# A change to a kernel

A Trainium2 kernel in raw Bass. Each change is traced through the code before it is run; then its result is given, and at the end why.

## The inputs

From the reference program:

~~~python
kernel_name = 'mk_xattn_ffn_d1_seqx_r2_c568e7'
~~~

The reference program's inputs, by name, type and shape:

~~~text
x: float32 [8, 512, 512]
ctx_1024: float32 [8, 512, 512]
L0_xattn_Wq: float32 [512, 512]
L0_xattn_bq: float32 [512]
L0_xattn_Wk: float32 [512, 512]
L0_xattn_bk: float32 [512]
L0_xattn_Wv: float32 [512, 512]
L0_xattn_bv: float32 [512]
L0_xattn_Wo: float32 [512, 512]
L0_xattn_bo: float32 [512]
L0_ffn_w_gate: float32 [1536, 512]
L0_ffn_w_up: float32 [1536, 512]
L0_ffn_w_down: float32 [512, 1536]
~~~

## The kernel

This version passes the check below. Parts that the changes do not touch are left out, as marked.

~~~python
from contextlib import ExitStack
import concourse.bass as bass
import numpy as np
from concourse import mybir
from concourse.alu_op_type import AluOpType as ALU
F32, F16, BF16 = mybir.dt.float32, mybir.dt.float16, mybir.dt.bfloat16
I16, U16 = mybir.dt.int16, mybir.dt.uint16
ACT = mybir.ActivationFunctionType
AXX = mybir.AxisListType.X
P = 128
B, S, E = 8, 512, 512
H, D = 16, 32
I = 1536
C = E // P
ST = S // P
HG = P // D
IC = I // P
BLOCK = 32
EPS = 1e-5
TINY = 1e-12
QMAX_W, QMAX_A = 7.0, 32767.0
X_UP = 16.0
W_UP = 256.0
QK_UP = 8.0
PROJ_DOWN = 1.0 / (X_UP * W_UP)
M_DOWN = 64.0
EXP_SCALE = 1.0 / (float(np.sqrt(D)) * QK_UP * QK_UP)
MASKED = -float(2.0 ** 100)
ROLE_Q = ("hi", "lo", "hi")
ROLE_K = ("hi", "hi", "lo")
KROWS = 3 * D
MROWS = KROWS + 2
PAIRS_LOOPED = 2
class Count:
    def __init__(self, sem):
        self.sem, self.n, self.turn, self.growth = sem, 0, None, 0
    def value(self, back=0):
        assert self.turn is None or self.n > back
        return self.n - back if self.turn is None else self.turn * self.growth + (self.n - back)
    def up(self, k=1):
        self.n += k
        return self.value()
    def enter(self, turn, growth):
        self.turn, self.growth, self.entered = turn, growth, self.n
    def leave(self, turns):
        assert self.n - self.entered == self.growth, (self.sem, self.n - self.entered, self.growth)
        self.turn, self.n = None, self.n + (turns - 1) * self.growth
def wait(eng, count_or_sem, value=None, past=None):
    sem = count_or_sem.sem if isinstance(count_or_sem, Count) else count_or_sem
    if value is None:
        value = count_or_sem.value()
    if not isinstance(value, int) or value > 0:
        eng.wait_ge(sem, value)
        if past and not isinstance(value, int):
            eng.sem_inc(past, 1)
class Batch:
    def __init__(self, c, turn=None):
        self.c, self.turn, self.par = c, turn, c % 2
    def index(self):
        return self.c if self.turn is None else self.turn * 2 + self.c
    def step(self, k):
        return Batch(self.c + k, self.turn)
def weight_stage(nc, wf, attn_w, wf_parts, wa_parts):
    N = IC // 2
    NB = 2 * 512 // BLOCK
    with ExitStack() as ctx:
        def sb(n, s, d):
            return ctx.enter_context(nc.sbuf_tensor("w_" + n, s, d))
# ... lines 69 to 77 left out
        bank = [ctx.enter_context(nc.psum_tensor(f"w_bank{k}", [P, 2, 512], F32)) for k in range(2)]
        def sem(n):
            return ctx.enter_context(nc.semaphore("w_" + n))
# ... lines 81 to 84 left out
        s_hi = sem("hi")
# ... lines 86 to 90 left out
        with nc.Block() as block:
            @block.sync
            def _(sp):
                def load(k, n):
                    sp.dma_start(raw[k][:], wf[n].rearrange("k p c -> p k c")).then_inc(s_in[k], 16)
                def store(k, n):
                    sp.wait_ge(s_lo, n + 1)
                    sp.dma_start(wf_parts[n].rearrange("k p a c -> p k a c"), parts[k][:]).then_inc(s_out[k], 16)
# ... lines 99 to 120 left out
            def _(pool):
                pool.memset(ident[:], 0.0).then_inc(s_id, 1)
                pool.wait_ge(s_id, 1)
                pool.affine_select(out=ident[:], in_=ident[:], compare_op=ALU.not_equal, fill=1.0, base=0,
                                   pattern=[[-1, P]], channel_multiplier=1).then_inc(s_id, 1)
            @block.scalar
            def _(act):
                for m in range(4):
                    act.wait_ge(s_ain[m % 2], 16 * (m // 2 + 1))
                    if m >= 2:
                        act.wait_ge(s_aout[m % 2], 16)
                    act.activation(ap[m % 2][:, 0], aw[m % 2][:], ACT.Copy, scale=W_UP).then_inc(s_ahi, 1)
                def pair(k, n, first):
                    act.wait_ge(s_t, n + 1)
                    if not first:
                        act.wait_ge(s_out[k], n * 8 - k * 8)
                    act.activation(parts[k][:, :, 0], bank[k][:], ACT.Copy, scale=W_UP).then_inc(s_hi, 1)
                pair(0, 0, True)
                pair(1, 1, True)
# ... lines 140 to 143 left out
            def _(dve):
# ... lines 145 to 164 left out
                def low(k, n):
                    dve.wait_ge(s_hi, n + 1)
                    dve.scalar_tensor_tensor(parts[k][:, :, 1], bank[k][:], W_UP, parts[k][:, :, 0],
                                             ALU.mult, ALU.subtract).then_inc(s_lo, 1)
# ... lines 169 to 180 left out
                def pair(k, n, first):
                    pe.wait_ge(s_q, n * 5 + 5)
                    if not first:
                        pe.wait_ge(s_lo, n - 1)
                    for t in range(2):
                        for c in range(C):
                            cols = slice(c * P, (c + 1) * P)
                            last = pe.transpose(bank[k][:, t, cols], deq[k][:, t, cols], ident[:])
                    last.then_inc(s_t, 1)
# ... lines 190 to 194 left out
def attention_stage(nc, x, ctxT, wa_parts, biases, rope, x1, xn2T, peak):
    with ExitStack() as ctx:
        def sb(n, s, d):
            return ctx.enter_context(nc.sbuf_tensor("a_" + n, s, d))
        def sem(n):
            return ctx.enter_context(nc.semaphore("a_" + n))
        W = {m: sb("W" + m, [P, 2, C, E], F16) for m in "qkvo"}
# ... lines 202 to 205 left out
        ct = sb("ct", [P, C, S], F32)
        sum1 = [ct[:, k] for k in range(2)]
        resid = [ct[:, 2 + k] for k in range(2)]
        xp = sb("xp", [P, 2, C, S], F16)
        cp = sb("cp", [P, 2, C, S], F16)
        tmp = sb("tmp", [P, 4, S], F32)
# ... lines 212 to 230 left out
        def ps(n, d=F32):
            return ctx.enter_context(nc.psum_tensor("a_" + n, [P, 512], d))
        proj = [ps(f"proj{k}") for k in range(2)]
# ... lines 234 to 245 left out
        s_evac = sem("proj_evac")
# ... lines 247 to 249 left out
        s_hi, s_lo = sem("hi"), sem("lo")
# ... lines 251 to 255 left out
        s_pv, s_pvread, s_norm = sem("pv"), sem("pv_read"), sem("norm")
# ... lines 257 to 265 left out
            s_norm: 16, s_aohi: 8, s_aolo: 8, s_res[0]: 64, s_res[1]: 64, s_resb: 8, s_x1: 8, s_ln2: 16, s_rstd2: 16,
            s_xn2: 8, s_peak: 10, s_x1out[0]: 64, s_x1out[1]: 64, s_xn2out: 32,
        }
        def run(eng, counts, turn):
            turn(Batch(-2), False, False)
            turn(Batch(-1), False, True)
            turn(Batch(0), False, True)
            turn(Batch(1), True, True)
            with eng.Fori(0, PAIRS_LOOPED) as i:
                for c in counts:
                    c.enter(i, growth[c.sem])
                turn(Batch(2, i), True, True)
                turn(Batch(3, i), True, True)
            for c in counts:
                c.leave(PAIRS_LOOPED)
            turn(Batch(6), True, True)
            turn(Batch(7), True, False)
            turn(Batch(8), True, False)
        def order(b, has_prev, has_next):
            here, n, p, nn = 0 <= b.c < B, b.step(1), b.step(-1), b.step(2)
            has_next_but_one = b.turn is not None or b.c + 2 < B
            def both(g, i):
                return ("exp", b, g, i), ("scores", b, g + 1, i)
            for step in (
                ("x", n),
                *both(0, 0), *both(0, 1), ("out", p, 0), *both(0, 2), *both(0, 3), *both(0, 4),
                ("out", p, 1), ("rows", b, 1), ("pv", b, 0), ("out", p, 2), ("ao_norm", b, 0),
                *both(1, 0), *both(1, 1), ("out", p, 3), ("out_end", p), *both(1, 2), ("ao_parts", b, 0),
                ("k", n, 0), *both(1, 3), *both(1, 4),
                ("k", n, 1), ("rows", b, 2), ("pv", b, 1), ("k", n, 2), ("ao_norm", b, 1),
                *both(2, 0), *both(2, 1), ("k", n, 3), *both(2, 2), ("k_end", n), *both(2, 3),
                ("ao_parts", b, 1), ("xn2", p), ("load", nn), *both(2, 4),
                ("q", n, 0), ("rows", b, 3), ("pv", b, 2), ("q", n, 1), ("ao_norm", b, 2),
                ("exp", b, 3, 0), ("exp", b, 3, 1), ("q", n, 2), ("exp", b, 3, 2), ("exp", b, 3, 3), ("q", n, 3),
                ("exp", b, 3, 4), ("q_end", n), ("ao_parts", b, 2),
                ("pv", b, 3), ("v", n, 0), ("v", n, 1), ("ao_norm", b, 3), ("norm_x", nn), ("v", n, 2),
                ("scores", n, 0, 0), ("scores", n, 0, 1), ("ao_parts", b, 3), ("v", n, 3), ("c_high", nn),
                *(("scores", n, 0, i) for i in range(2, 5)), ("rows", n, 0), ("c_low", nn),
            ):
                if (step[1] is b and here or step[1] is n and has_next or step[1] is p and has_prev
                        or step[1] is nn and has_next_but_one):
                    yield step
        def heads_blocks(pair, transposed):
            a, z = 2 * pair, 2 * pair + 1
            if transposed:
                return [[(a, 0, 0)], [(a, 1, 0), (a, 3, 384)], [(z, 0, 0)], [(z, 1, 0), (z, 3, 384)],
                        [(a, 2, 0), (z, 2, 256)]]
            return [[(a, 3, 0)], [(a, 2, 0), (a, 0, 384)], [(z, 3, 0)], [(z, 2, 0), (z, 0, 384)],
                    [(a, 1, 0), (z, 1, 256)]]
        def two_units(i, transposed):
            return [(u, heads_blocks(u // 5, transposed)[u % 5]) for u in (2 * i, 2 * i + 1)]
        def stack(sp, dst, src, roles, s):
            for j in range(HG):
                for r, role in enumerate(roles):
                    sp.dma_start(dst[r * D:(r + 1) * D, :, j, :],
                                 src[j * D:(j + 1) * D, 0 if role == "hi" else 1, :, :]).then_inc(s, 16)
        s_past = {e: sem(f"past_{e}") for e in ("sp", "pool", "dve", "act")}
        with nc.Block() as block:
            @block.sync
            def _(sp):
                def sp_wait(*what):
                    wait(sp, *what, past=s_past["sp"])
# ... lines 328 to 338 left out
                def load_resid(t, st):
                    sp_wait(x1c)
                    sp.dma_start(resid[st % 2], x[t.index(), st * P:(st + 1) * P, :]).then_inc(s_res[st % 2], 16)
                def turn(b, has_prev, has_next):
                    for kind, t, *arg in order(b, has_prev, has_next):
                        if kind == "load":
# ... lines 345 to 349 left out
                            sp_wait(clo)
                            sp.dma_start(ct[:], ctxT[t.index()].rearrange("(c p) t -> p c t", p=P)).then_inc(s_c, 16)
                        elif kind == "c_low":
                            clo.up()
# ... lines 354 to 386 left out
                        elif kind == "xn2":
                            full.up(ST)
                            sp_wait(s_evac, evac.up(ST))
                            sp.dma_start(xn2T[t.index()], ct[:]).then_inc(s_xn2out, 16)
                            xn2out.up(16)
                run(sp, counts, turn)
# ... lines 393 to 396 left out
            def _(pool):
                def pool_wait(*what):
                    wait(pool, *what, past=s_past["pool"])
# ... lines 400 to 419 left out
                def resid_bias(st):
                    pool_wait(s_res[st % 2], res[st % 2].up(16))
                    pool.tensor_tensor(resid[st % 2], resid[st % 2], b_o[:], ALU.add).then_inc(s_resb, 1)
                def turn(b, has_prev, has_next):
                    for kind, t, *arg in order(b, has_prev, has_next):
# ... lines 425 to 432 left out
                        elif kind in "kq":
                            eo = arg[0]
                            pool_wait(s_rot, rotc.up())
                            pool.tensor_tensor(rot[:, eo % 2], rot[:, eo % 2], sin[:], ALU.mult).then_inc(s_mul, 1)
                        elif kind == "out":
                            if arg[0] == 0:
# ... lines 439 to 451 left out
            @block.scalar
            def _(act):
                full, lo, xn2c, clo = (Count(s) for s in (s_full, s_lo, s_xn2, s_clo))
                tfull, pv, c_in, summ, norm, aolo = (Count(s) for s in (s_tfull, s_pv, s_c, s_sum, s_norm, s_aolo))
                kst, qst = Count(s_kst), Count(s_qst)
                x1out, xn2out = [Count(s) for s in s_x1out], Count(s_xn2out)
                counts = [full, lo, xn2c, clo, tfull, pv, c_in, summ, norm, aolo, kst, qst, *x1out, xn2out]
                act.wait_ge(s_w, 160)
                act.wait_ge(s_dc, 4)
                def high(item):
                    wait(act, s_sum, summ.up())
                    act.activation(qkp[:, 0, item], tmp[:, item], ACT.Copy).then_inc(s_hi, 1)
                def turn(b, has_prev, has_next):
                    for kind, t, *arg in order(b, has_prev, has_next):
                        if kind == "c_high":
                            wait(act, s_c, c_in.up(16))
                            wait(act, full)
                            act.activation(cp[:, 0], ct[:], ACT.Copy, scale=X_UP).then_inc(s_chi, 1)
                        elif kind == "c_low":
                            clo.up()
                        elif kind == "x":
                            for ec in range(C):
                                wait(act, s_full, full.up())
                                wait(act, s_lo, lo.value(3))
                                act.activation(xp[:, 0, ec], proj[ec % 2][:], ACT.Copy, scale=X_UP).then_inc(s_hi, 1)
                                act.activation(tmp[:, ec], proj[ec % 2][:], ACT.Copy, scale=X_UP).then_inc(s_evac, 1)
                                lo.up()
                        elif kind in "kq":
                            bias = b_k if kind == "k" else b_q
                            for eo in arg:
                                wait(act, s_full, full.up())
                                wait(act, s_lo, lo.value(3))
                                act.activation(tmp[:, eo], proj[eo % 2][:], ACT.Identity, bias=bias[:, eo:eo + 1],
                                               scale=PROJ_DOWN * QK_UP).then_inc(s_evac, 1)
                                lo.up()
                                if eo == 2:
                                    wait(act, qst if kind == "k" else kst)
                                if eo >= 2:
                                    high(eo - 2)
                        elif kind in ("k_end", "q_end"):
                            high(2)
                            high(3)
                            (kst if kind == "k_end" else qst).up(192)
                        elif kind == "v":
                            for tb in arg:
                                wait(act, s_full, full.up())
                                act.activation(v[:, tb], proj[tb % 2][:], ACT.Copy, scale=PROJ_DOWN * X_UP).then_inc(s_evac, 1)
                        elif kind == "exp":
                            for u, _ in two_units(arg[1], True):
                                wait(act, s_tfull, tfull.up())
                                if u == 0:
                                    wait(act, pv)
                                act.activation(pt[:, u], sct[u % 2][:], ACT.Exp, scale=EXP_SCALE).then_inc(s_exp, 1)
                        elif kind == "pv":
                            wait(act, s_pv, pv.up())
                            wait(act, aolo)
                            act.activation(att[:], ps_o[:], ACT.Copy).then_inc(s_pvread, 1)
                            act.activation(rden[:], ps_d[:], ACT.Copy).then_inc(s_pvread, 1)
                        elif kind == "ao_parts":
                            g = arg[0]
                            wait(act, s_norm, norm.up(2))
                            act.activation(aop[t.par][:, 0, g], att[:], ACT.Identity,
                                           bias=b_v[:, g:g + 1]).then_inc(s_aohi, 1)
                            aolo.up()
                        elif kind == "out":
                            for st in arg:
                                wait(act, s_full, full.up())
                                wait(act, clo)
                                if st == 0:
                                    wait(act, xn2out)
                                wait(act, x1out[st % 2])
                                if st >= 2:
                                    wait(act, s_xn2, xn2c.value(1))
                                act.activation(sum1[st % 2], proj[st % 2][:], ACT.Copy,
                                               scale=PROJ_DOWN).then_inc(s_evac, 1)
                                x1out[st % 2].up(16)
                                xn2c.up()
                        elif kind == "xn2":
                            for st in range(ST):
                                wait(act, s_full, full.up())
                                for c in x1out:
                                    wait(act, c)
                                act.activation(ct[:, st], proj[st % 2][:], ACT.Copy).then_inc(s_evac, 1)
                            xn2out.up(16)
                run(act, counts, turn)
            @block.vector
            def _(dve):
                x_in, rstdc, ln, xn = Count(s_x), Count(s_rstd), Count(s_ln), Count(s_xn)
                hi, evac, mul, summ, rotc = Count(s_hi), Count(s_evac), Count(s_mul), Count(s_sum), Count(s_rot)
                chi, lo, sfull, sread, mc, minn = (Count(s) for s in (s_chi, s_lo, s_sfull, s_sread, s_m, s_min))
                pvr, norm, aohi, resb = Count(s_pvread), Count(s_norm), Count(s_aohi), Count(s_resb)
                cosc, aolo = Count(s_cos), Count(s_aolo)
                x1c, ln2, rstd2c, xn2c, pk = Count(s_x1), Count(s_ln2), Count(s_rstd2), Count(s_xn2), Count(s_peak)
                counts = [x_in, rstdc, ln, xn, hi, evac, mul, summ, rotc, chi, lo, sfull, sread, mc, minn,
                          pvr, norm, aohi, resb, x1c, ln2, rstd2c, xn2c, pk, aolo, cosc]
                dve.memset(peak[:], 0.0).then_inc(s_dc, 1)
                for k in range(2):
                    dve.memset(ks[k][KROWS:P, :, :, :], M_DOWN)
                dve.wait_ge(s_w, 160)
                for t, up in ((b_q, QK_UP), (b_k, QK_UP), (b_v, X_UP)):
                    dve.tensor_scalar(t[:], t[:], up, None, ALU.mult).then_inc(s_dc, 1)
                def rotate(item):
                    wait(dve, s_evac, evac.up())
                    wait(dve, summ, past=s_past["dve"])
                    dve.stream_shuffle(rot[:, item % 2], tmp[:, item % 4],
                                       [(d + D // 2) % D for d in range(D)]).then_inc(s_rot, 1)
                    rotc.up()
                    wait(dve, s_rot, rotc.value())
                    dve.tensor_tensor(tmp[:, item % 4], tmp[:, item % 4], cos[:], ALU.mult).then_inc(s_cos, 1)
                def rope_sum(item):
                    wait(dve, s_cos, cosc.up())
                    wait(dve, s_mul, mul.up())
                    dve.tensor_tensor(tmp[:, item % 4], tmp[:, item % 4], rot[:, item % 2], ALU.add).then_inc(s_sum, 1)
                    summ.up()
                def low(item, dst):
                    wait(dve, s_hi, hi.up())
                    dve.tensor_tensor(dst[:, 1, item % 4], tmp[:, item % 4], dst[:, 0, item % 4],
                                      ALU.subtract).then_inc(s_lo, 1)
                    lo.up()
                def norm_x1(st):
                    wait(dve, s_rstd2, rstd2c.up(2))
                    dve.tensor_scalar(xt[:, st], sum1[st % 2], mv2[:, st, 0:1], rstd2[:, st:st + 1],
                                      ALU.subtract, ALU.mult).then_inc(s_xn2, 1)
                    xn2c.up()
                def top_x1(st):
                    wait(dve, s_xn2, xn2c.value())
                    wait(dve, s_peak, pk.value())
                    dve.tensor_reduce(peak_b[:, st:st + 1], xt[:, st], AXX, ALU.max,
                                      apply_absolute_value=True).then_inc(s_peak, 1)
                    pk.up()
                def turn(b, has_prev, has_next):
                    for kind, t, *arg in order(b, has_prev, has_next):
# ... lines 584 to 662 left out
                        elif kind == "out":
                            for st in arg:
                                wait(dve, s_evac, evac.up())
                                wait(dve, s_resb, resb.up())
                                dve.tensor_tensor(sum1[st % 2], sum1[st % 2], resid[st % 2], ALU.add).then_inc(s_x1, 1)
                                wait(dve, s_x1, x1c.up())
                                wait(dve, xn2c)
                                dve.bn_stats(stats2[:, st], sum1[st % 2]).then_inc(s_ln2, 1)
                                wait(dve, s_ln2, ln2.up(), past=s_past["dve"])
                                dve.bn_aggr(mv2[:, st], stats2[:, st]).then_inc(s_ln2, 1)
# ... lines 673 to 684 left out
            def _(pe):
# ... lines 686 to 691 left out
                def next_bank():
                    evac.up()
                    wait(pe, s_evac, evac.value(2))
                    return proj[(evac.n - 1) % 2]
                def product(bank, left, right):
                    n = 0
                    for c in range(C):
                        for a, z in ((0, 0), (0, 1), (1, 0)):
                            last = pe.matmul(bank[:], left(a, c), right(z, c), start=n == 0, stop=n == 3 * C - 1)
                            n += 1
                    last.then_inc(s_full, 1)
                def turn(b, has_prev, has_next):
                    for kind, t, *arg in order(b, has_prev, has_next):
# ... lines 705 to 755 left out
                        elif kind == "exp":
# ... lines 757 to 759 left out
                            for _, blocks in two_units(i, True):
                                exp.up()
                                wait(pe, s_exp, exp.value(2))
                                bank = sct[(exp.n - 1) % 2]
                                for j, tb, col in blocks:
# ... lines 765 to 770 left out
                        elif kind == "pv":
                            g = arg[0]
                            wait(pe, exp)
                            wait(pe, pvr)
                            where = {}
# ... lines 776 to 806 left out
T = B
PIECES = 3
CH = IC // PIECES
CW = PIECES * S
RING = 6
RMAX = bass.bass_isa.ReduceOp.max
(X_MAX, X_S, X_INV, X_UNIT, G_MAX, G_S, G_INV, U_MAX, U_S, U_INV, F_MAX, F_UNIT, F_S, F_INV,
 O_MAX, O_UNIT, O_S, O_MUL, TOP, TMP, N_SCALARS) = range(21)
def tiles_in_pairs(eng, counts, growth, turn):
    turn(0, False)
    with eng.Fori(0, T // 2 - 2) as i:
        for c in counts:
            c.enter(i, growth[c.sem])
        turn(i * 2 + 2, False)
    for c in counts:
        c.leave(T // 2 - 2)
    turn(T - 2, True)
def three_pass_product(pe, bank, chunks, left, right):
    n = 0
    for c in range(chunks):
        for a, z in ((0, 0), (0, 1), (1, 0)):
            last = pe.matmul(bank, left(a, c), right(z, c), start=n == 0, stop=n == 3 * chunks - 1)
            n += 1
    return last
class Scalars:
    def __init__(self, dve, table, sem):
        self.dve, self.table, self.sem, self.n = dve, table, sem, 0
    def col(self, k):
        return self.table[:, k:k + 1]
    def after(self, ins):
        ins.then_inc(self.sem, 1)
        self.n += 1
        self.dve.wait_ge(self.sem, self.n)
    def quantisation(self, top, unit, scale, inverse):
        dve, col = self.dve, self.col
        if unit is None:
            self.after(dve.tensor_scalar(col(scale), col(top), 1.0 / QMAX_A, TINY, ALU.mult, ALU.max))
            self.after(dve.reciprocal(col(inverse), col(scale)))
            return
        self.after(dve.tensor_scalar(col(TMP), col(top), col(unit), 1.0 / QMAX_A, ALU.mult, ALU.mult))
        self.after(dve.tensor_scalar(col(scale), col(TMP), TINY, None, ALU.max))
        self.after(dve.reciprocal(col(TMP), col(scale)))
        self.after(dve.tensor_tensor(col(inverse), col(TMP), col(unit), ALU.mult))
def gate_stage(nc, wf, wf_parts, xn2T, x_int, g_raw, table, peak_x, peak_g, w_next):
    NB = 2 * 512 // BLOCK
    W_AT, W_DONE = (0, 3, 6), (2, 5, 8)
    with ExitStack() as ctx:
        def sb(n, s, d):
            return ctx.enter_context(nc.sbuf_tensor("g_" + n, s, d))
        def sem(n):
            return ctx.enter_context(nc.semaphore("g_" + n))
# ... lines 858 to 860 left out
        xp = [sb(f"xp{k}", [P, 2, C, S], F16) for k in range(2)]
        stage = [sb(f"stage{k}", [P, PIECES, S], F32) for k in range(2)]
        top = sb("top", [P, 2 * CH], F32)
        bank = [ctx.enter_context(nc.psum_tensor(f"g_bank{k}", [P, S], F32)) for k in range(RING)]
# ... lines 865 to 869 left out
        wbank = ctx.enter_context(nc.psum_tensor("g_wbank", [P, 2, 512], F32))
# ... lines 871 to 876 left out
        s_int, s_hi, s_lo = sem("int"), sem("hi"), sem("lo")
        s_full, s_evac, s_top, s_peak = sem("full"), sem("evac"), sem("top"), sem("peak")
# ... lines 879 to 883 left out
        with nc.Block() as block:
            @block.sync
            def _(sp):
                def sp_wait(*what):
                    wait(sp, *what, past=s_past["sp"])
                ints, lo, evac, wq = Count(s_int), Count(s_lo), Count(s_evac), Count(s_wq)
                def load_weights(j, tile):
                    for k in range(2):
                        sp.dma_start(wraw[j][:, k], wf[tile + k]).then_inc(s_wraw[j], 16)
                def load(k, t):
                    sp_wait(s_int, ints.value(1))
                    ints.up()
                    sp.dma_start(xn[k][:], xn2T[t]).then_inc(s_x[k], 16)
# ... lines 897 to 904 left out
                def store_parts(k, t):
                    sp_wait(s_lo, lo.up())
                    sp.dma_start(x_int[t], xp[k][:]).then_inc(s_xst[k], 16)
                def turn(t, last):
                    for k in range(2):
# ... lines 910 to 930 left out
            def _(pool):
                pool.memset(ident[:], 0.0).then_inc(s_id, 1)
                pool.wait_ge(s_id, 1)
                pool.affine_select(out=ident[:], in_=ident[:], compare_op=ALU.not_equal, fill=1.0, base=0,
                                   pattern=[[-1, P]], channel_multiplier=1).then_inc(s_id, 1)
                pool.wait_ge(s_ready, 1)
                pool.partition_all_reduce(table[:, X_MAX:X_MAX + 1], table[:, TOP:TOP + 1], P, RMAX).then_inc(s_max, 1)
            @block.scalar
            def _(act):
                ints, full, xst, st, tops = (Count(s_int), Count(s_full), [Count(s) for s in s_xst],
                                             [Count(s) for s in s_st], Count(s_top))
                def high(k):
                    wait(act, s_int, ints.up())
                    wait(act, full)
                    wait(act, xst[k])
                    xst[k].up(16)
                    act.activation(xp[k][:, 0], xi[k][:], ACT.Copy).then_inc(s_hi, 1)
                wt = Count(s_wt)
                def weights_high(t, j):
                    wait(act, s_wt, wt.up(), past=s_past["act"])
                    for k in range(2):
                        act.activation(w_next[:, t * 3 + (2 * j + k), 0].rearrange("p c n -> p (c n)"), wbank[:, k],
                                       ACT.Copy, scale=W_UP).then_inc(s_whi, 1)
                def turn(t, last):
                    for k in range(2):
                        for c in range(CH):
# ... lines 957 to 964 left out
                            for j in range(PIECES):
                                wait(act, s_full, full.up())
                                act.activation(stage[c % 2][:, j], bank[(c * PIECES + j) % RING][:],
                                               ACT.Copy).then_inc(s_evac, 1)
                    weights_high(t, 2)
                high(0)
                tiles_in_pairs(act, [ints, full, *xst, *st, tops, wt], growth, turn)
            @block.vector
            def _(dve):
# ... lines 974 to 981 left out
                def integers(k):
                    wait(dve, s_x[k], x[k].up(16))
                    wait(dve, s_lo, lo.value(1))
                    dve.tensor_scalar(xi[k][:].rearrange("p c (s n) -> p c s n", s=ST),
                                      xn[k][:].rearrange("p s (c n) -> p c s n", c=C),
                                      sc.col(X_INV), None, ALU.mult).then_inc(s_int, 1)
                    wait(dve, s_hi, hi.up())
                    dve.tensor_tensor(xp[k][:, 1], xi[k][:], xp[k][:, 0], ALU.subtract).then_inc(s_lo, 1)
                    lo.up()
                wq, wraw_in, whi, wlo = Count(s_wq), [Count(s) for s in s_wraw], Count(s_whi), Count(s_wlo)
# ... lines 992 to 1008 left out
                def weights_low(t, j):
                    wait(dve, s_whi, whi.up(2))
                    for k in range(2):
                        hi_part, lo_part = (w_next[:, t * 3 + (2 * j + k), a].rearrange("p c n -> p (c n)") for a in range(2))
                        dve.scalar_tensor_tensor(lo_part, wbank[:, k], W_UP, hi_part,
                                                 ALU.mult, ALU.subtract).then_inc(s_wlo, 1)
                    wlo.up(2)
# ... lines 1016 to 1038 left out
            def _(pe):
                lo, evac, wq, wlo = Count(s_lo), Count(s_evac), Count(s_wq), Count(s_wlo)
                pe.wait_ge(s_id, 2)
                def transpose_weights(j):
                    wait(pe, s_wq, wq.up(5))
                    wait(pe, wlo)
                    wlo.up(2)
                    for k in range(2):
                        for c in range(C):
                            cols = slice(c * P, (c + 1) * P)
                            last = pe.transpose(wbank[:, k, cols], wdeq[j][:, k, cols], ident[:])
                    last.then_inc(s_wt, 1)
                def turn(t, last):
                    for k in range(2):
                        wait(pe, s_lo, lo.up())
                        for ic in range(IC):
# ... lines 1055 to 1060 left out
                            three_pass_product(pe, bank[ic % RING][:], C, lambda a, c: w[:, ic, a, c],
                                               lambda z, c: xp[k][:, z, c]).then_inc(s_full, 1)
                    transpose_weights(2)
                tiles_in_pairs(pe, [lo, evac, wq, wlo], growth, turn)
def up_stage(nc, x_int, g_raw, u_raw, table, peak_g, peak_u, peak_f, gq, w):
    with ExitStack() as ctx:
        def sb(n, s, d):
            return ctx.enter_context(nc.sbuf_tensor("u_" + n, s, d))
        def sem(n):
            return ctx.enter_context(nc.semaphore("u_" + n))
        xp = [sb(f"xp{k}", [P, 2, C, S], F16) for k in range(2)]
# ... lines 1072 to 1076 left out
        bank = [ctx.enter_context(nc.psum_tensor(f"u_bank{k}", [P, S], F32)) for k in range(RING)]
# ... lines 1078 to 1081 left out
        s_full, s_evac, s_top, s_peak = sem("full"), sem("evac"), sem("top"), sem("peak")
# ... lines 1083 to 1087 left out
        with nc.Block() as block:
            @block.sync
            def _(sp):
                def sp_wait(*what):
                    wait(sp, *what, past=s_past["sp"])
                evac, gqc = Count(s_evac), Count(s_gq)
                def load_gate(t, c):
                    sp_wait(s_gq, gqc.value(1))
                    gqc.up()
                    sp.dma_start(raw[c % 2][:], g_raw[t, c]).then_inc(s_g[c % 2], 16)
                def turn(t, last):
                    for k in range(2):
                        for c in range(CH):
                            sp_wait(s_evac, evac.up(PIECES))
                            sp.dma_start(u_raw[t + k, c], stage[c % 2][:].rearrange("p a n -> p (a n)")
                                         ).then_inc(s_st[c % 2], 16)
                            if c == 0 and not (last and k):
                                sp.dma_start(xp[1 - k][:], x_int[t + k + 1]).then_inc(s_x[1 - k], 16)
                            if not (last and k and c + 2 >= CH):
                                load_gate(t + k + (c + 2) // CH, (c + 2) % CH)
                sp.dma_start(xp[0][:], x_int[0]).then_inc(s_x[0], 16)
                load_gate(0, 0)
                load_gate(0, 1)
# ... lines 1111 to 1114 left out
            def _(pool):
                pool.wait_ge(s_ready, 1)
                pool.partition_all_reduce(table[:, G_MAX:G_MAX + 1], table[:, TOP:TOP + 1], P, RMAX).then_inc(s_max, 1)
            @block.scalar
            def _(act):
# ... lines 1120 to 1122 left out
                def turn(t, last):
                    for k in range(2):
                        for c in range(CH):
# ... lines 1126 to 1131 left out
                            act.activation(ints, raw[c % 2][:], ACT.Copy,
                                           scale=table[:, G_INV:G_INV + 1]).then_inc(s_gq, 1)
                            for j in range(PIECES):
                                wait(act, s_full, full.up())
                                act.activation(stage[c % 2][:, j], bank[(c * PIECES + j) % RING][:],
                                               ACT.Copy).then_inc(s_evac, 1)
                            wait(act, s_gq, gqc.up())
                            wait(act, s_ftop, ftop.value(1), past=s_past["act"])
                            ftop.up()
                            act.activation(sig[c % 2][:], ints, ACT.Sigmoid,
                                           scale=table[:, G_S:G_S + 1]).then_inc(s_sig, 1)
                tiles_in_pairs(act, [full, tops, ftop, gqc, *st, *g], growth, turn)
            @block.vector
# ... lines 1145 to 1179 left out
            def _(pe):
                x, evac = [Count(s) for s in s_x], Count(s_evac)
                def turn(t, last):
                    for k in range(2):
                        wait(pe, s_x[k], x[k].up(16))
                        for ic in range(IC):
                            evac.up()
                            wait(pe, s_evac, evac.value(RING))
                            three_pass_product(pe, bank[ic % RING][:], C, lambda a, c: w[:, ic, a, c],
                                               lambda z, c: xp[k][:, z, c]).then_inc(s_full, 1)
                tiles_in_pairs(pe, [*x, evac], growth, turn)
def peak_stage(nc, u_raw, table, peak_u, peak_f, peak_o, gq):
    with ExitStack() as ctx:
        def sb(n, s, d):
            return ctx.enter_context(nc.sbuf_tensor("p_" + n, s, d))
        def sem(n):
            return ctx.enter_context(nc.semaphore("p_" + n))
# ... lines 1197 to 1209 left out
        with nc.Block() as block:
            @block.sync
            def _(sp):
                def sp_wait(*what):
                    wait(sp, *what, past=s_past["sp"])
                uqc = Count(s_uq)
                def turn(t, last):
                    for k in range(2):
                        for c in range(CH):
                            sp_wait(s_uq, uqc.value(1))
                            uqc.up()
                            sp.dma_start(raw[c % 2][:], u_raw[t + k, c]).then_inc(s_u[c % 2], 16)
                tiles_in_pairs(sp, [uqc], growth, turn)
            @block.gpsimd
            def _(pool):
                pool.wait_ge(s_ready, 1)
                pool.partition_all_reduce(table[:, U_MAX:U_MAX + 1], table[:, TOP:TOP + 1], P, RMAX).then_inc(s_max, 1)
                pool.wait_ge(s_ready, 2)
                pool.partition_all_reduce(table[:, F_MAX:F_MAX + 1], table[:, TOP:TOP + 1], P, RMAX).then_inc(s_max, 1)
            @block.scalar
            def _(act):
                f, fq, o, u, sigqc, sig_c = Count(s_f), Count(s_fq), Count(s_o), [Count(s) for s in s_u], Count(s_sigq), Count(s_sig)
                act.wait_ge(s_set, 1)
                def sigmoid(t, c):
                    wait(act, fq, past=s_past["act"])
                    act.activation(sig[c % 2][:], gq[:, t, c], ACT.Sigmoid,
                                   scale=table[:, G_S:G_S + 1]).then_inc(s_sig, 1)
                def up_integers(c):
                    wait(act, s_u[c % 2], u[c % 2].up(16))
                    wait(act, s_o, o.value(1))
                    o.up()
                    act.activation(uq[c % 2][:], raw[c % 2][:], ACT.Copy,
                                   scale=table[:, U_INV:U_INV + 1]).then_inc(s_uq, 1)
                def gate_integers(t, c):
                    wait(act, s_f, f.up(), past=s_past["act"])
                    act.activation(gq[:, t, c], sig[c % 2][:], ACT.Copy,
                                   scale=table[:, F_INV:F_INV + 1]).then_inc(s_fq, 1)
                    fq.up()
                def turn(t, last):
                    for n in range(2 * CH):
                        if not last or n < 2 * CH - 1:
                            sigmoid(t + (n + 1) // CH, (n + 1) % CH)
                        gate_integers(t + n // CH, n % CH)
                        up_integers(n % CH)
# ... lines 1254 to 1268 left out
                def gate(t, c):
                    wait(dve, s_sig, sigc.up())
                    wait(dve, s_f, f.value(1))
                    dve.tensor_scalar(sigq[c % 2][:], sig[c % 2][:], 65536.0, None, ALU.mult).then_inc(s_sigq, 1)
                def gate_product(t, c):
                    wait(dve, s_sigq, sigqc.up())
                    dve.tensor_tensor(sig[c % 2][:], gq[:, t, c], sigq[c % 2][:], ALU.mult).then_inc(s_f, 1)
                    f.up()
                def product(t, c):
                    wait(dve, s_fq, fq.up())
                    wait(dve, s_uq, uqc.up())
                    wait(dve, s_top, tops.value(1))
                    dve.tensor_tensor(prod[c % 2][:], gq[:, t, c], uq[c % 2][:], ALU.mult).then_inc(s_o, 1)
                def largest(n):
                    wait(dve, s_o, o.up())
                    dve.tensor_reduce(top[:, n:n + 1], prod[n % 2][:], AXX, ALU.max,
                                      apply_absolute_value=True).then_inc(s_top, 1)
                    tops.up()
# ... lines 1287 to 1304 left out
def down_stage(nc, u_raw, x1, out, table, peak_o, gq, w):
    with ExitStack() as ctx:
        def sb(n, s, d):
            return ctx.enter_context(nc.sbuf_tensor("d_" + n, s, d))
        def sem(n):
            return ctx.enter_context(nc.semaphore("d_" + n))
# ... lines 1311 to 1315 left out
        bank = [ctx.enter_context(nc.psum_tensor(f"d_bank{k}", [P, E], F32)) for k in range(8)]
# ... lines 1317 to 1320 left out
        s_uq, s_oi, s_hi, s_lo, s_pass, s_full, s_y = (sem(n) for n in ("uq", "oi", "hi", "lo", "pass", "full", "y"))
# ... lines 1322 to 1324 left out
        with nc.Block() as block:
            @block.sync
            def _(sp):
                def sp_wait(*what):
                    wait(sp, *what, past=s_past["sp"])
                uqc, y = Count(s_uq), Count(s_y)
                out_c = [Count(s) for s in s_out]
                def load(t, c):
                    sp_wait(s_uq, uqc.value(1))
                    uqc.up()
                    sp.dma_start(raw[c % 2][:], u_raw[t, c]).then_inc(s_u[c % 2], 16)
                def chunks(t, last_tile):
                    for c in range(CH):
                        if not (last_tile and c == CH - 1):
                            load(t + (c + 1) // CH, (c + 1) % CH)
                def rows(t):
                    for st in range(ST):
                        sp_wait(out_c[st % 2])
                        out_c[st % 2].up(16)
                        sp.dma_start(res[st % 2][:], x1[t, st * P:(st + 1) * P, :]).then_inc(s_r[st % 2], 16)
                        sp_wait(s_y, y.up())
                        sp.dma_start(out[t, st * P:(st + 1) * P, :], res[st % 2][:]).then_inc(s_out[st % 2], 16)
                def turn(t, last):
                    for k in range(2):
                        if not (last and k):
                            chunks(t + k + 1, last)
                        rows(t + k)
# ... lines 1352 to 1357 left out
            def _(pool):
                pool.wait_ge(s_ready, 1)
                pool.partition_all_reduce(table[:, O_MAX:O_MAX + 1], table[:, TOP:TOP + 1], P, RMAX).then_inc(s_max, 1)
            @block.scalar
            def _(act):
                u, oi_c, passed, full = [Count(s) for s in s_u], Count(s_oi), Count(s_pass), Count(s_full)
                def up_integers(c):
                    wait(act, s_u[c % 2], u[c % 2].up(16))
                    wait(act, oi_c)
                    act.activation(uq[c % 2][:], raw[c % 2][:], ACT.Copy,
                                   scale=table[:, U_INV:U_INV + 1]).then_inc(s_uq, 1)
                def high(c):
                    wait(act, s_oi, oi_c.up())
                    if c < CH - 1:
                        wait(act, s_pass, passed.value(CH - 2))
                        passed.up()
                    else:
                        wait(act, full)
                        full.up(ST)
                    act.activation(op[:, c, 0].rearrange("p a n -> p (a n)"), oi[c % 2][:], ACT.Copy).then_inc(s_hi, 1)
                def turn(t, last):
                    for k in range(2):
                        for c in range(CH):
                            if not (last and k and c == CH - 1):
                                up_integers((c + 1) % CH)
                            high(c)
# ... lines 1384 to 1394 left out
                def integers(t, c):
                    wait(dve, s_uq, uqc.up())
                    wait(dve, lo)
                    dve.scalar_tensor_tensor(oi[c % 2][:], gq[:, t, c], sc.col(O_MUL), uq[c % 2][:],
                                             ALU.mult, ALU.mult).then_inc(s_oi, 1)
                def chunks(t, last_tile):
                    for c in range(CH):
                        if not (last_tile and c == CH - 1):
                            integers(t + (c + 1) // CH, (c + 1) % CH)
                        wait(dve, s_hi, hi.up())
                        dve.tensor_tensor(op[:, c, 1].rearrange("p a n -> p (a n)"), oi[c % 2][:],
                                          op[:, c, 0].rearrange("p a n -> p (a n)"), ALU.subtract).then_inc(s_lo, 1)
                        lo.up()
                def rows(t):
                    for st in range(ST):
                        wait(dve, s_full, full.up())
                        wait(dve, s_r[st % 2], r[st % 2].up(16))
                        dve.scalar_tensor_tensor(res[st % 2][:], bank[(full.n - 1) % 8][:], sc.col(O_S),
                                                 res[st % 2][:], ALU.mult, ALU.add).then_inc(s_y, 1)
                        y.up()
                def turn(t, last):
                    for k in range(2):
                        if not (last and k):
                            chunks(t + k + 1, last)
                        rows(t + k)
# ... lines 1420 to 1447 left out
def block_program(nc, x, ctxT, wf, attn_w, b_qkv, b_o, rope, out):
    def scratch(name, shape, dtype):
        return nc.dram_tensor("scratch_" + name, shape, dtype, kind="Internal").ap()
# ... lines 1451 to 1457 left out
    with ExitStack() as ctx:
        def sb(name, shape, dtype):
            return ctx.enter_context(nc.sbuf_tensor(name, shape, dtype))
# ... lines 1461 to 1472 left out
def rope_tables():
    inv = (np.float32(1.0) / np.float32(10000.0) ** (np.arange(0, D, 2, dtype=np.float32) / np.float32(D))).astype(np.float32)
    angle = inv[:, None] * np.arange(S, dtype=np.float32)[None, :]
    cos, sin = np.cos(angle), np.sin(angle)
    return np.stack([np.tile(cos, (2 * HG, 1)), np.tile(np.concatenate([-sin, sin]), (HG, 1))]).astype(np.float32)
def kernel(**inputs):
# ... lines 1479 to 1493 left out
    args = [nc.dram_tensor(k, v.shape, mybir.dt.from_np(v.dtype), kind="ExternalInput").ap() for k, v in arrays.items()]
    out = nc.dram_tensor("out", (B, S, E), F32, kind="ExternalOutput").ap()
# ... lines 1496 to 1499 left out
~~~

## The check

Each version is built for the chip and then run in the instruction-level simulator with its race detector on. The run must end, and the outputs must be finite and agree with the reference within bounds. A version can fail by a data race, a semaphore race, a deadlock, NaN or inf, wrong values, a read of memory that it has not written, or a refusal by the build. The simulator fills memory that was never written with NaN and refuses most reads of bytes that still belong to an earlier tile. The race detector takes semaphore waits and drains, with what follows from them, as order. Queue order serves between TensorE's matmuls and transposes, except in the row-tile case below; on another engine it does not order a compute instruction's write after an earlier compute instruction's read, whatever the distance. It also counts as data races, when nothing orders them, two engines on one PSUM bank and 32-partition quadrant, reads included; two matmuls from different row tiles of one tiling mode into one bank and quadrant; and two Pool instructions in which different Q7 cores both read or both write the same 16 partitions, the cores being counted from each operand's start partition. A wait on an engine's compute instruction covers its earlier compute instructions. Most reads of SBUF or PSUM bytes last written under another tensor's name are refused, padding included.

## Change 1, to the kernel above

~~~diff
--- before.py
+++ after.py
@@ -287,20 +287,19 @@
             def both(g, i):
                 return ("exp", b, g, i), ("scores", b, g + 1, i)
             for step in (
-                ("x", n),
-                *both(0, 0), *both(0, 1), ("out", p, 0), *both(0, 2), *both(0, 3), *both(0, 4),
-                ("out", p, 1), ("rows", b, 1), ("pv", b, 0), ("out", p, 2), ("ao_norm", b, 0),
-                *both(1, 0), *both(1, 1), ("out", p, 3), ("out_end", p), *both(1, 2), ("ao_parts", b, 0),
-                ("k", n, 0), *both(1, 3), *both(1, 4),
-                ("k", n, 1), ("rows", b, 2), ("pv", b, 1), ("k", n, 2), ("ao_norm", b, 1),
-                *both(2, 0), *both(2, 1), ("k", n, 3), *both(2, 2), ("k_end", n), *both(2, 3),
-                ("ao_parts", b, 1), ("xn2", p), ("load", nn), *both(2, 4),
-                ("q", n, 0), ("rows", b, 3), ("pv", b, 2), ("q", n, 1), ("ao_norm", b, 2),
-                ("exp", b, 3, 0), ("exp", b, 3, 1), ("q", n, 2), ("exp", b, 3, 2), ("exp", b, 3, 3), ("q", n, 3),
-                ("exp", b, 3, 4), ("q_end", n), ("ao_parts", b, 2),
-                ("pv", b, 3), ("v", n, 0), ("v", n, 1), ("ao_norm", b, 3), ("norm_x", nn), ("v", n, 2),
-                ("scores", n, 0, 0), ("scores", n, 0, 1), ("ao_parts", b, 3), ("v", n, 3), ("c_high", nn),
-                *(("scores", n, 0, i) for i in range(2, 5)), ("rows", n, 0), ("c_low", nn),
+                *both(0, 0), *both(0, 1), ("c_high", n), ("x", n), *both(0, 2), ("c_low", n), *both(0, 3),
+                ("out", p, 0), *both(0, 4), ("out", p, 1), ("rows", b, 1), ("out", p, 2), ("pv", b, 0),
+                *both(1, 0), *both(1, 1), ("out", p, 3), ("out_end", p), *both(1, 2), ("ao_norm", b, 0),
+                ("k", n, 0), ("k", n, 1), *both(1, 3), ("ao_parts", b, 0), *both(1, 4), ("k", n, 2),
+                ("rows", b, 2), ("pv", b, 1),
+                *both(2, 0), *both(2, 1), ("k", n, 3), *both(2, 2), ("ao_norm", b, 1), ("k_end", n), ("q", n, 0),
+                ("xn2", p), ("load", nn), *both(2, 3), ("ao_parts", b, 1), *both(2, 4),
+                ("q", n, 1), ("rows", b, 3), ("q", n, 2), ("pv", b, 2),
+                ("exp", b, 3, 0), ("exp", b, 3, 1), ("norm_x", nn), ("q", n, 3), ("exp", b, 3, 2),
+                ("exp", b, 3, 3), ("q_end", n), ("ao_norm", b, 2), ("exp", b, 3, 4), ("ao_parts", b, 2),
+                ("pv", b, 3), ("v", n, 0), ("v", n, 1), ("ao_norm", b, 3),
+                ("scores", n, 0, 0), ("scores", n, 0, 1), ("ao_parts", b, 3),
+                *(("scores", n, 0, i) for i in range(2, 5)), ("v", n, 2), ("rows", n, 0), ("v", n, 3),
             ):
                 if (step[1] is b and here or step[1] is n and has_next or step[1] is p and has_prev
                         or step[1] is nn and has_next_but_one):
~~~

### Trace

1. The diff has one hunk, the step list in `order`. No instruction body, buffer shape or growth constant changes.
 - `("c_high", nn)` and `("c_low", nn)` leave the end of the turn. They become `("c_high", n)` and `("c_low", n)` near the start of the next one. They touch `ct`, `cp`, `s_c`, `s_chi` and `s_clo`.
 - `("x", n)` moves behind two `both` pairs (`xt`, `proj`, `xp`, `tmp`).
 - The `out`, `rows`, `pv`, `ao_norm` and `ao_parts` steps shift (`sum1`, `resid`, `att`, `aop`, `ps_o`).
 - `k`, `q`, `k_end`, `q_end` shift, and `q_end` now precedes `("exp", b, 3, 4)` (`tmp`, `rot`, `qkp`, stacks).
 - `xn2`, `load` and `norm_x` shift (`ct`, `xt`), `norm_x` now coming before `q 3`.
 - `v 2` and `v 3` move around `scores n 0` and `rows n 0`.

2. Occurrence counts. Before, `c_high nn` ran in turns -2 to 5. Now it runs where `has_next` holds.
 - Turn -2 has `has_next` False, so nothing runs. Turn -1 handles batch 0, turn 0 batch 1, turn 1 batch 2, the looped turns 2 to 5 batches 3 to 6, and turn 6 batch 7.
 - Turn 7 has `has_next` False. That gives eight in both versions.
 - The Fori body holds two turns and so two of each step, which makes the `s_clo` growth 2 as before. The assertion in `leave` holds.
 - Every other step appears once per turn in both lists: five `exp` per group, scores for groups 1 to 3 plus `n 0`, and four each of k, q, v and out.

3. Does `c_high n` read `ct` before it is loaded or after it is overwritten?
 - Turn -2 does `load` 0 and `norm_x` 0. Turn -1 begins with `wait(act, s_c, c_in.up(16))`, value 16, then reads `ct`. `c_low 0` follows, so `clo` is 1.
 - `load` 1 in turn -1 waits on `clo`, value 1. Turn 0 waits for `s_c` 32.
 - In a middle turn the order is `c_high n`, `x n`, `c_low n`, `out p 0`. ACT's `out` does `wait(act, clo)` with `clo.up()` already counted for batch n, so `sum1[0] = ct[:, 0]` is written only after the DVE has read `ct`. That closes the ACT side.

4. `resid` is `ct[:, 2 + k]`, written by SP in `load_resid` after `sp_wait(x1c)`. Does SP start it before `c_low n`? Its call sites are in left-out lines. If they sit under the `out` branch, the new order still puts `c_low n` first. An `x` branch would now come before `c_low n`, but it carries batch n while the residual belongs to p, so nothing printed points there. This stays unproven.

5. Writes to `cp`. `c_high n` overwrites `cp[:, 0]`, last read by the previous turn's `v 3`. ACT has done `full.up()` and waited for that `v 3` before the turn ended, and `c_high` also does `wait(act, full)`. The DVE part follows `s_chi`, so its write to `cp[:, 1]` is ordered behind the same matmuls. `k n 0` comes after `c_low n` in the list, so its operand exists.

6. `xp`, `tmp` and `lo`. The relative order x, k 0-3, `k_end`, q 0-3, `q_end` is unchanged.
 - At `q 0`, with 8 items counted since the turn's x began, `lo.value(3)` asks for 5. That is the low part of k item 0, which frees `tmp[:, 0]`.
 - `x n` item 0 similarly asks for the low part of the previous q item 0.
 - At `q` with `eo == 2` ACT waits `kst`, counted at `k_end`. SP issues that stack before it reaches `xn2` and `load`, and ACT finishes `xn2` before `q 2`. No cycle appears.

7. Attention buffers.
 - `pt`: `exp g+1 0` waits `pv`. The new list has `pv b 0` before `both(1,0)`, `pv b 1` before `both(2,0)`, `pv b 2` before `exp 3 0`, and `pv b 3` before the next turn's `both(0,0)`.
 - `rows b 1`, `b 2`, `b 3` and `n 0` each follow the fifth scores step of their group and precede that group's first exp.
 - `att` and `rden`: ACT's `pv` waits `aolo`. Each `ao_norm g` and `ao_parts g` lies between `pv g` and the next `pv`.
 - `v`: all four writes follow `pv b 3`, whose `s_pv` wait is on ACT. `v 2` and `v 3` now come late, but the next `pv` on TensorE waits for exps that ACT issues after them, and a wait on an engine's compute instruction covers its earlier compute instructions.

8. `xt`, `norm_x`, `xn2`, `load`. `x n` still precedes `out p`, which overwrites `xt` through `norm_x1`. `out_end`, `xn2 p`, `load nn` and `norm_x nn` keep their order. `xn2` writes `ct` after `full.up()` of its transposes, which depend on `norm_x1` and hence on the `resid` reads. The `out` step at `st == 0` waits `xn2out`. Moving `norm_x nn` ahead of `q 3` moves it on every engine alike, so its statistics cannot wait on a later step.

9. PSUM `proj` banks. `next_bank` counts each product and waits `evac.value(2)`. All engines walk the same generator, so alternation and counts agree whatever the interleaving. The Trainium skill's PSUM page has two engines on one bank and quadrant raise a collision; the `s_full`/`s_evac` handshake still separates writer and reader.

10. The stacks. `k_end n` already ran while batch b's exps and scores were live, and the printed `ks[k]` for two k shows two K buffers. `q_end n` used to follow `exp b 3 4` and now precedes it. If the Q stack has one buffer, SP would overwrite operands that `exp b 3 4` still reads, a data race. If it has two, the write lands in the other parity. The Q allocation and SP's `q_end` branch are left out. Old spacing (`q 3`, one exp, `q_end`) resembles that of `k 3`, one `both`, `k_end`, so latency alone explains the old place.

11. Weighing. Counts, `ct`, `cp`, `xp`, `tmp`, `pt`, `att`, `v` and `proj` close on printed lines. Two exposures rest on left-out lines: the residual prefetch and, more seriously, the early `q_end`, where a single Q buffer would give a race. No printed line shows a fault. The riskiest visible access, ACT's write to `sum1` over the context tile, is closed by `wait(act, clo)`. The forecast is a pass, with a data race as the alternative.

Verdict before the run: it passes the check (chance of passing: 69 in 100).

### Result

The version failed with a data race.

~~~text
PsumBankConflict: PSUM bank conflict (core 0): PE WRITE(a_proj0) and the earlier Activation READ(a_proj0) both use PSUM bank 0, partitions 0-31, and nothing orders them: the earlier instruction is Activation instruction #174 and engine PE is only synchronized with Activation instructions through #173.
Prior Instruction I-1714 : ACT Activation wait:S[a_x1_out1]>=32 out=[dt.float32@a_ct_set:[[2048, 128], [1, 512]]] in=[dt.float32@a_proj0_set:[[512, 128], [1, 512]], 0, 1, 0] func=ActivationFunctionType.Copy  update:S[a_proj_evac]++1
Current Instruction I-6798 :  PE Matmult wait:S[a_proj_evac]>=45 out=[dt.float32@a_proj0_set:[[512, 128], [1, 128]]] in=[dt.float32@a_ident_set:[[128, 128], [1, 128]], dt.float32@a_xt_set+512:[[2048, 128], [1, 128]]] start_tensor_calc=True stop_tensor_calc=True is_transpose=True tile_size=(128, 128) tile_position=(0, 0) 
~~~

## Trying a fix

The message sets a TensorE transpose into `a_proj0`, waiting for `a_proj_evac` 45, against ACT #174 reading that bank after `a_x1_out1` 32: `xn2` of batch 0, row block 0. `next_bank` alternates over all products; ACT picks `proj[st % 2]`. In turn 1, 32 earlier products plus four `x`, four `out` and four `k` make 44. The moved `("q", n, 0)` is 45, so `xn2` blocks 0 and 1 are 46 and 47. TensorE puts 46 in bank 1 and 47 in bank 0, and 47 waits only for 45. ACT reads block 0 from bank 0, wrong data too. Step 9 missed that parity. A repair must give `xn2` an even start; putting `q 0` behind it suffices without re-indexing. The other printed groups already start even.

~~~diff
--- before.py
+++ after.py
@@ -293,6 +293,6 @@
                 ("k", n, 0), ("k", n, 1), *both(1, 3), ("ao_parts", b, 0), *both(1, 4), ("k", n, 2),
                 ("rows", b, 2), ("pv", b, 1),
-                *both(2, 0), *both(2, 1), ("k", n, 3), *both(2, 2), ("ao_norm", b, 1), ("k_end", n), ("q", n, 0),
-                ("xn2", p), ("load", nn), *both(2, 3), ("ao_parts", b, 1), *both(2, 4),
+                *both(2, 0), *both(2, 1), ("k", n, 3), *both(2, 2), ("ao_norm", b, 1), ("k_end", n),
+                ("xn2", p), ("load", nn), ("q", n, 0), *both(2, 3), ("ao_parts", b, 1), *both(2, 4),
                 ("q", n, 1), ("rows", b, 3), ("q", n, 2), ("pv", b, 2),
                 ("exp", b, 3, 0), ("exp", b, 3, 1), ("norm_x", nn), ("q", n, 3), ("exp", b, 3, 2),
~~~

With four `k` products done, `xn2` starts at product 45 in bank 0, and its four blocks match `proj[st % 2]`; `q 0` then starts at 49, again bank 0. Occurrence counts and loop growth stay the same, and `xn2` precedes `q 0` as in the passing version. The failing run got as far as turn 1, which speaks for the early `q_end` and the residual loads. A fault later in the loop or in the last turns could still show. Chance of passing: 77 in 100.

The patched version passed the check.

The run confirms the cure: `xn2` again follows an even number of products, in the check and not on a chip. `q_end` still comes before the last `exp`, so the forecast's guess about it and the residual loads, which rested on left-out lines, held there. Given up is only `q 0` ahead of `xn2` and `load`. "A repair must give `xn2` an even start" is too strong: a ScalarE read that followed TensorE's running count would agree too.

## Why change 1 failed

A reader with a local index into alternating banks, `proj[st % 2][:]`, agrees with a writer that counts all products only where each group begins after an even number of products. Both lines are printed; TensorE's `xn2` branch is left out, but the message, with block 1 of `xt` going into `a_proj0` behind `a_proj_evac` 45, fits `next_bank`; before the change only whole groups of four preceded `xn2`.

A chip would be harmed: the Trainium skill's PSUM page makes overlapping accesses by two engines to one bank and quadrant an error. Even without overlap, block 0 copies another product into `ct` (not run).

The trace in hindsight. Step 9 went wrong: "All engines walk the same generator, so alternation and counts agree whatever the interleaving." It checked the counts and took the bank index for granted, although `return proj[(evac.n - 1) % 2]` and ScalarE's `proj[st % 2][:]` are both printed.

Step 1 did not record that `("q", n, 0)` crosses `("xn2", p)`. Step 8 said the `xn2` copy follows its transposes, but did not ask from which bank it reads. The end of step 9, that the `s_full`/`s_evac` handshake still separates writer and reader, is false for `xn2`. So are step 11's claims that `proj` closes on printed lines and that no printed line shows a fault.

The exposures of steps 4 and 10, the residual prefetch and the early `q_end`, are not what failed. The patched version keeps both as the change placed them, and the check reported no race there.

To carry over. When steps that share alternating PSUM banks are reordered, compare how the writer and the reader compute the bank index, and recount the running total at each place where a group, or a part of one, now follows other products than before.
